# A change to a kernel

A Trainium2 kernel in raw Bass. Each change is traced through the code before it is run; then its result is given, and at the end why.

## The inputs

From the reference program:

~~~python
kernel_name = 'mk_xattn_ffn_d1_seqx_r4_3b887f'
~~~

The reference program's inputs, by name, type and shape:

~~~text
x: float32 [8, 512, 256]
ctx_1024: float32 [8, 1024, 256]
mask_BxS2_bf1: bool [8, 1024]
L0_xattn_Wq: float32 [1024, 256]
L0_xattn_Wkv: float32 [2048, 256]
L0_xattn_Wout: float32 [256, 1024]
L0_xattn_b_out: float32 [256]
L0_ffn_ln1_g: float32 [256]
L0_ffn_ln1_b: float32 [256]
L0_ffn_w1: float32 [1024, 256]
L0_ffn_b1: float32 [1024]
L0_ffn_ln2_g: float32 [1024]
L0_ffn_ln2_b: float32 [1024]
L0_ffn_w2: float32 [256, 1024]
L0_ffn_b2: float32 [256]
~~~

## The kernel

This version passes the check below. Parts that the changes do not touch are left out, as marked.

~~~python
from contextlib import ExitStack
import concourse.bass as bass
from concourse import mybir
ALU = mybir.AluOpType
ACT = mybir.ActivationFunctionType
F32 = mybir.dt.float32
F32R = mybir.dt.float32r
BF16 = mybir.dt.bfloat16
U8 = mybir.dt.uint8
P = 128
B, NQ, NKV, D = 8, 512, 1024, 256
HEADS, DH = 16, 64
QT = NQ // P
DC = D // P
QUAD = 4
PAIR = QUAD // 2
QUADS = HEADS // QUAD
STEPS = B * QUADS
SLOTS = QUAD * QT
KC = NKV // P
NH = NKV // 512
HID = 1024
HC = HID // P
EPS = 1e-5
MASKED = 3e38
LARGEST = 3.4e38
T_LAG, PV_LAG, U_LAG = 6, 7, 8
X_STATS, X_MEAN, X_VAR, X_ADD, X_NORM = 1, 2, 3, 4, 5
UNITS = {0: ("v", 0, 0), 1: ("q", 0, 1), 3: ("k", 0, 2), 4: ("k", 0, 3), 5: ("v", 0, 1), 7: ("v", 0, 2),
         8: ("q", 1, 0), 9: ("v", 0, 3), 11: ("k", 1, 0), 12: ("o", -1, 0), 13: ("k", 1, 1), 15: ("o", -1, 1)}
X_UNIT = 6
RING = [UNITS[s] for s in range(SLOTS) if s in UNITS and UNITS[s][0] != "v"]
PER_QUAD = {"k": 4, "q": 2, "v": 4, "o": 2, "x": 1}
X_AHEAD = QT + 1
WEIGHT_SPLITS = {2: ("wq", 1, 0), 5: ("wk", 1, 0), 7: ("wo", -1, 0), 10: ("wv", 1, 0)}
VALUE_SPLITS = {0: ("us", -1, 0), 8: ("us", -1, 1)}
TILE_SPLITS = {2: [("xn", 0), ("xn", 1)], 6: [("ctx", 0), ("ctx", 1)], 10: [("ctx", 2), ("ctx", 3)]}
RESTS_BY_VECTOR = {2: ("xn", 0), 6: ("ctx", 0), 10: ("ctx", 2)}
RESTS_BY_GPSIMD = {3: ("xn", 1), 7: ("ctx", 1), 11: ("ctx", 3)}
PIECES = {"wo": 1, "wk": 1, "wq": 1, "wv": 1, "us": 2}
TILES_OF = {"xn": 2, "ctx": 4}
WEIGHTS = ("wq", "wk", "wo", "wv")
TILES_IN = [("xn", 0), ("xn", 1), ("ctx", 0), ("ctx", 1), ("ctx", 2), ("ctx", 3)]
RAW = 2
HALVES = 2
CHUNKS = D // DH
KEYS = 256
TOKENS = NQ // HALVES
TILES = 2 * QT
TILES_ALL = B * QT
Y_LEAD, HN_LEAD, YB_LEAD, H_LEAD = 4, 3, 3, 2
TURN_LAG, DOWN_LAG, OUT_LAG = 2, 3, 3
STORE_LAG = 3
PAIRS = B // 2
FEED_AT = {(STEPS - 1, 8): -4, (STEPS - 1, 12): -3, (STEPS, 5): -2, (STEPS, 6): -1, (STEPS, 9): 0,
           (STEPS, 10): 1, (STEPS + 1, 0): 2}
FEED_BESIDE_AT = {**{at: f for at, f in FEED_AT.items() if f != 1}, (STEPS, 13): 1}
FEED_LATER = range(3, TILES_ALL + OUT_LAG)
def step(at):
    return QUADS * at[0] + at[1]
def valid(at, dn):
    return not isinstance(at[0], int) or 0 <= step(at) + dn < STEPS
def wait(eng, sem, i, per, off):
    if isinstance(i, int) and per * i + off <= 0:
        return
    assert isinstance(i, int) or per + off > 0
    eng.wait_ge(sem, per * i + off)
def wait_batch(eng, sem, at, per, off):
    wait(eng, sem, at[0], per, off)
def wait_step(eng, sem, at, per, off):
    wait(eng, sem, at[0], per * QUADS, per * at[1] + off)
def turn(at, dn):
    return (at[1] + dn) % QUADS
def has_job(at, kind, dn):
    return valid(at, dn)
def takes_tiles(at):
    return at[1] == QUADS - 1 and valid(at, 1)
def is_first(at):
    return isinstance(at[0], int) and at[0] < 0
def stand_alone(eng, passed):
    eng.sem_inc(passed, 1)
def wait_for(eng, sem, count):
    if count > 0:
        eng.wait_ge(sem, count)
def tile_ok(f, lag):
    return 0 <= f - lag < TILES_ALL
def stats_ok(f):
    return -Y_LEAD <= f < TILES_ALL
def stats_done(f):
    return f + Y_LEAD + 1
def at_lag(s, lag):
    x = (s - lag) % SLOTS
    return (s - lag) // SLOTS, x // QT, x % QT
def run_loop(eng, body):
    for n in range(-1, STEPS + 2):
        body((n // QUADS, n % QUADS))
class Weights:
    def __init__(self, sb):
        self.t1, self.t2 = sb("t1", [P, DC, HID], F32R), sb("t2", [P, HC, D], F32R)
        self.scale = sb("w_mean", [P, 2])
        self.inv_sq = sb("w2_inv_sq", [P, 1])
        self.two_ones = sb("two_ones", [P, P], F32R)
        self.shift_row = sb("shift_row", [P, D])
def first_stage(nc, x, b_out, w1T, w2T, b1, n2, b2, weights, xnT, y, b1_kept):
    with ExitStack() as ctx:
        sb = lambda name, shape, dt=F32: ctx.enter_context(nc.sbuf_tensor(name, shape, dt))
        sem = lambda name: ctx.enter_context(nc.semaphore(name))
        rows, xn, yrow = sb("n_rows", [P, QT, D]), sb("n_xn", [P, QT, D]), sb("n_y", [P, QT, D])
        xnt = sb("n_xnt", [P, DC, NQ])
        bout, b2_row = sb("n_bout", [P, D]), sb("b2_row", [P, D])
        ident, ones, half = sb("n_ident", [P, P]), sb("n_ones", [P, P]), sb("n_half", [P, QT])
# ... lines 112 to 118 left out
        b1_parts, b1_made = sb("b1_parts", [2, HID], F32R), sem("b1_made")
        ps = ctx.enter_context(nc.psum_tensor("n_ps", [P, DC, NQ], F32))
        sum_ps = ctx.enter_context(nc.psum_tensor("sum_ps", [P, 512], F32))
        n2_ps = ctx.enter_context(nc.psum_tensor("n2_ps", [P, 512], F32))
# ... lines 123 to 128 left out
        with nc.Block() as block:
# ... lines 130 to 183 left out
            def _(act):
                for w, src, dst in ((1, w2_raw, below), (0, w1_raw, above)):
                    act.wait_ge(w_in[w], 16)
                    act.activation(dst[:], src[:], ACT.Abs, accum_out=abs_part[:, w:w + 1]).then_inc(absed, 1)
                act.wait_ge(const, 2)
                act.wait_ge(vec_in, 48)
                for c in range(HC):
                    last = act.activation(n2_cols[:, c], ones[:], ACT.Copy, scale=n2_sb[:, c:c + 1])
                last.then_inc(n2_ready, 1)
                act.wait_ge(turned, 1)
                act.activation(xnt[:], ps[:], ACT.Copy).then_inc(copied, 1)
            @block.vector
            def _(dve):
# ... lines 197 to 212 left out
                def then(ins):
                    ins.then_inc(prep, 1)
                    steps[0] += 1
                    dve.wait_ge(prep, steps[0])
# ... lines 217 to 224 left out
                    dve.tensor_tensor(t[:].rearrange("p c n -> p (c n)"), above[:], below[:], ALU.subtract)\
                        .then_inc(ternary, 1)
                    dve.wait_ge(ternary, 2 - w)
                dve.wait_ge(vec_in, 48)
                then(dve.tensor_scalar(b1_scaled[:], b1_raw[:], w_scale[0:2, 0:1], None, ALU.mult))
                then(dve.tensor_copy(b1_hi[:], b1_scaled[:]))
                then(dve.tensor_tensor(b1_parts[:], b1_scaled[:], b1_hi[:].bitcast(F32), ALU.subtract))
                dve.tensor_copy(b1_parts[0:1], b1_hi[0:1].bitcast(F32)).then_inc(b1_made, 1)
                then(dve.tensor_scalar(weights.two_ones[:], ones[:], 0.0, None, ALU.mult))
                for h in range(HALVES):
                    dve.tensor_copy(weights.two_ones[h * DH:h * DH + 2], ones[h * DH:h * DH + 2])
                dve.tensor_tensor(weights.inv_sq[:], w_scale[:, 1:2], w_scale[:, 1:2], ALU.mult)
                dve.wait_ge(shifted, 1)
                dve.scalar_tensor_tensor(weights.shift_row[:], n2_ps[:, 0:D], w_mean[:, 1:2], b2_row[:],
                                         ALU.mult, ALU.add)
def main_stage(nc, x, b_out, ctxT, mask, wq, wk, wv, wo, xnT, y, g1, n1, g2, weights, b1_kept, out):
    with ExitStack() as ctx:
        sb = lambda name, shape, dt=F32: ctx.enter_context(nc.sbuf_tensor(name, shape, dt))
        sem = lambda name: ctx.enter_context(nc.semaphore(name))
        raw_w = sb("raw_w", [P, 2, 512])
# ... lines 245 to 255 left out
        x_row, x_n, y_row, x_t = (sb(f"x_{n}", [P, D]) for n in ("row", "n", "y", "t"))
        bout, half = sb("bout", [P, D]), sb("half", [P, 1])
        x_stats, x_mv, x_var, x_rstd = sb("x_stats", [P, 6]), sb("x_mv", [P, 2]), sb("x_var", [P, 1]), sb("x_rstd", [P, 1])
        t1, t2, shift_row = weights.t1, weights.t2, weights.shift_row
        half2, g1_sb, n1_sb = sb("half2", [P, 2]), sb("g1_sb", [P, DC]), sb("n1_sb", [P, DC])
        g_stats, y_stats = sb("g_stats", [P, 2, 2, 6]), sb("y_stats", [P, 2, 6])
        mv, var, rstd, neg_mean = sb("f_mv", [P, 2, 2, 2]), sb("f_var", [P, 2, 2]), sb("f_rstd", [P, 4, 2]), sb("neg_mean", [P, 2])
        rowsum, rinv = sb("rowsum", [P, SLOTS]), sb("rinv", [P, SLOTS])
        ident = sb("ident", [P, P])
        s_ps = ctx.enter_context(nc.psum_tensor("s_ps", [P, 2, NH, 512], F32))
        t_ps = ctx.enter_context(nc.psum_tensor("t_ps", [P, 2, NQ], F32))
        m_ps = ctx.enter_context(nc.psum_tensor("m_ps", [P, HALVES, 512], F32))
        early, late = ExitStack(), ctx.enter_context(ExitStack())
        sbe = lambda name, shape, dt=F32: early.enter_context(nc.sbuf_tensor(name, shape, dt))
# ... lines 270 to 282 left out
        sbf = lambda name, shape, dt=F32: late.enter_context(nc.sbuf_tensor(name, shape, dt))
        y_in = sbf("y_in", [P, 2, QT, D])
        hn, ht_hi, ht_lo = sbf("hn", [P, 4, D]), sbf("ht_hi", [P, 2, DC, P], F32R), sbf("ht_lo", [P, 2, DC, P], F32R)
        g2_row, ht = sbf("g2_row", [P, HID]), sbf("ht", [P, 4, DC, P])
        b1_parts = sbf("b1_parts_f", [P, HID], F32R)
        act_out, yb = sbf("act_out", [P, 2, HID]), sbf("yb", [P, 2, QT, D])
        out_sb = sbf("out_sb", [P, 2, QT, D])
        gn, gm = sbf("gn", [P, 2, HID]), sbf("gm", [P, 2, HID])
        gt_hi, gt_lo = sbf("gt_hi", [P, 2, HC, P], F32R), sbf("gt_lo", [P, 2, HC, P], F32R)
        f_ps = s_ps[:].rearrange("p r h n -> p r (h n)")
        h_ps, o_ps = t_ps[:, 0], t_ps[:, 1]
        g_ps = m_ps[:].rearrange("p h (c q) -> p h c q", q=DH)
        def by_token_half(tile):
            return tile.rearrange("p c (h q) -> p h c q", h=HALVES)
        ident0, ident_ready = sem("ident0"), sem("ident_ready")
        bout_in, half_set, x_in = sem("bout_in"), sem("half_set"), sem("x_in")
        x_stat, x_aggr, x_vared, x_rstded = sem("x_stat"), sem("x_aggr"), sem("x_vared"), sem("x_rstded")
        x_normed, y_added = sem("x_normed"), sem("y_added")
        tile_stored = sem("tile_stored")
        loaded = {w: sem(f"loaded_{w}") for w in WEIGHTS}
        piece_in = {(kind, m): sem(f"in_{kind}{m}") for kind, m in TILES_IN}
        split = {k: sem(f"split_{k}") for k in PIECES}
        tile_hi = {k: sem(f"tile_hi_{k}") for k in TILES_OF}
# ... lines 306 to 321 left out
        vec_in, y_in_s, b1_in = sem("f_vec_in"), [sem("y_in_s0"), sem("y_in_s1")], sem("b1_in")
# ... lines 323 to 326 left out
        h_turned, h_taken, h_hi, h_lo = sem("h_turned"), sem("h_taken"), sem("h_hi"), sem("h_lo")
        up, gelued, negated = sem("up"), sem("gelued"), sem("negated")
        gn_ready, gm_ready, g_turned, g_hi, g_lo = (sem(n) for n in ("gn_ready", "gm_ready", "g_turned", "g_hi", "g_lo"))
        down, out_ready, out_stored = sem("down"), sem("out_ready"), [sem("out_stored0"), sem("out_stored1")]
        def units_are_over(eng, kinds):
            for kind in kinds:
                eng.wait_ge(unit[kind], PER_QUAD[kind] * STEPS)
        def unit_to_evacuate(s):
            if (s - 1) % SLOTS not in UNITS:
                return None
            kind, dn, m = UNITS[(s - 1) % SLOTS]
            return kind, dn + (s - 1) // SLOTS, m
        def part(kind, m, k, q):
            if kind == "q":
                return q[:, m, 0].rearrange("p (t n) -> p t n", t=HALVES)
            return k[:, m // 2 * 2:m // 2 * 2 + 2, m % 2 * KEYS:(m % 2 + 1) * KEYS]
        def halves(tile):
            return tile if len(tile.shape) == 3 else tile.rearrange("p (t n) -> p t n", t=HALVES)
        block = ctx.enter_context(nc.Block())
        @block.sync
        def _(sp):
            def of_batch(b):
                return bass.ds(b, 1) if not isinstance(b, int) else slice(b, b + 1)
            def load_weights(at, kind, dn):
                if not valid(at, dn):
                    return
                if kind == "wq":
                    wait_step(sp, split["wo"], at, 2, -2)
                elif kind == "wk":
                    wait_step(sp, split["wv"], at, 2, 2 * dn)
# ... lines 357 to 380 left out
            def load_tile_in(at, kind, m):
# ... lines 382 to 385 left out
                before, m0 = TILES_IN[user]
                wait_batch(sp, tile_split[before, m0], at, 1, 2 if p >= RAW else 1)
                dst = raw_in[:, p % RAW]
                if kind == "xn" and m == 0:
# ... lines 390 to 396 left out
            def load_tile(at):
                if valid(at, 1):
                    wait_step(sp, x_normed, at, 1, 1)
                    wait_step(sp, y_added, at, 1, 1)
                    n = (step(at) + X_AHEAD) % STEPS
                    rows = x.rearrange("b (t p) d -> (b t) p d", p=P)
                    src = rows[n:n + 1] if isinstance(n, int) else rows[bass.ds(n, 1)]
                    sp.dma_start(x_row[:], src.rearrange("o p d -> p (o d)")).then_inc(x_in, 16)
            def store_tile_of_y(at):
                if valid(at, 1):
                    b, t = at[0] + (at[1] + X_AHEAD) // QT, (at[1] + X_AHEAD) % QT
                    wait_step(sp, y_added, at, 1, 2)
                    sp.dma_start(y[of_batch(b), :, t].rearrange("o p d -> p (o d)"), y_row[:]).then_inc(tile_stored, 16)
            def store_tile_of_xn(at):
                if valid(at, 1):
                    b, tile = at[0] + (at[1] + X_AHEAD) // QT, (at[1] + X_AHEAD) % QT
                    t, cols = tile // HALVES, slice(tile % HALVES * P, (tile % HALVES + 1) * P)
                    wait_step(sp, done["x"], at, 1, 2)
                    for h in range(HALVES):
                        first = 0 if h == t else DC
                        sp.dma_start(xnT[of_batch(b), t, :, first:first + DC, cols].rearrange("o p c q -> p (o c) q"),
                                     x_t[h * DH:(h + 1) * DH].rearrange("p (c q) -> p c q", c=DC)).then_inc(tile_stored, 16)
            def double_queries(at, dn, m):
                if not valid(at, dn):
                    return
                wait_step(sp, done["q"], at, PAIR, PAIR * dn + m + 1)
                for t in range(HALVES):
                    own, other = slice(t * DH, (t + 1) * DH), slice((1 - t) * DH, (2 - t) * DH)
                    sp.dma_start(q_both[own, :, m, 1].bitcast(F32), q_both[other, :, m, 0].bitcast(F32))\
                        .then_inc(q_copied[m], 16)
            def load_y(b):
                if b >= 2:
                    sp.wait_ge(hn_ready, QT * (b - 1))
                    sp.wait_ge(yb_ready, QT * (b - 1))
                sp.dma_start(y_in[:, b % 2], y[b]).then_inc(y_in_s[b % 2], 16)
            def store_out(b):
                sp.wait_ge(out_ready, QT * (b + 1))
                sp.dma_start(out[b].rearrange("(t p) d -> p t d", p=P), out_sb[:, b % 2]).then_inc(out_stored[b % 2], 16)
            def start_feed():
                units_are_over(sp, "q")
                for b in range(2):
                    load_y(b)
                units_are_over(sp, "k")
                for dst, src in ((g1_sb[:], g1), (n1_sb[:], n1), (g2_row[:], g2.unsqueeze(0).partition_broadcast(P))):
                    sp.dma_start(dst, src).then_inc(vec_in, 16)
                sp.wait_ge(b1_zeroed, 1)
                for h in range(HALVES):
                    sp.dma_start(b1_parts[h * DH:h * DH + 2].bitcast(F32), b1_kept).then_inc(b1_in, 16)
            def body(at):
                b, q = at
                if step(at) == STEPS:
                    start_feed()
                if step(at) > STEPS:
                    return
                for kind, m in TILES_IN[:RAW]:
                    load_tile_in(at, kind, m)
                load_weights(at, "wq", 1)
                load_tile(at)
                if q == 1:
                    if not (isinstance(b, int) and b == 0):
                        wait_step(sp, done["o"], at, 2, -2)
                        sp.dma_start(y[of_batch(b - 1)].rearrange("o p t d -> p (o t) d"), y_sb[:]).then_inc(y_stored, 16)
                        wait_batch(sp, y_stored, at, 16, 0)
                    sp.dma_start(y_sb[:], y[of_batch(b)].rearrange("o p t d -> p (o t) d")).then_inc(y_loaded, 16)
                if q == QUADS - 1 and valid(at, 1):
                    wait_batch(sp, bias_ready, at, 2, 2)
                    sp.dma_start(mask_raw[:], mask[b + 1:b + 2, :].partition_broadcast(P) if isinstance(b, int)
                                 else mask[bass.ds(b + 1, 1), :].partition_broadcast(P)).then_inc(mask_loaded, 16)
                load_weights(at, "wk", 1)
                if valid(at, 0):
                    double_queries(at, 0, 1)
                for kind, m in TILES_IN[RAW:2 * RAW]:
                    load_tile_in(at, kind, m)
                double_weights(at, "wq")
                load_weights(at, "wo", -1)
                double_weights(at, "wk")
                load_weights(at, "wv", 1)
                store_tile_of_y(at)
                for kind, m in TILES_IN[2 * RAW:]:
                    load_tile_in(at, kind, m)
                store_tile_of_xn(at)
                double_queries(at, 1, 0)
                double_weights(at, "wv")
            sp.dma_start(bout[:], b_out.unsqueeze(0).partition_broadcast(P)).then_inc(bout_in, 16)
            run_loop(sp, body)
            sp.wait_ge(done["o"], 2 * STEPS)
            sp.dma_start(y[B - 1], y_sb[:]).then_inc(y_stored, 16)
            sp.wait_ge(y_stored, 16 * B)
            sp.wait_ge(tile_stored, 16 * 3 * STEPS)
            for b in range(2, B + STORE_LAG):
                if b < B:
# ... lines 488 to 491 left out
        def operands(job):
            kind, _, m = job
            if kind == "us":
                return u_raw[:, m], u_hi[:, m], u_lo[:, m]
            hi, lo = {"wq": (wq_hi[:, 0], wq_lo[:, 0]), "wk": (wk_hi[:, 0], wk_lo[:, 0]),
                      "wv": (wv_hi[:, 0], wv_lo[:, 0]), "wo": (wo_hi, wo_lo)}[kind]
            return raw_w[:, WEIGHTS.index(kind) % 2].rearrange("p (c n) -> p c n", c=DC), hi[:], lo[:]
        def tile_operands(kind, m):
            src = raw_in[:, TILES_IN.index((kind, m)) % RAW]
            if kind == "ctx":
                return src.rearrange("p (c n) -> p c n", c=CHUNKS), ctx_hi[:, m], ctx_lo[:, m]
            return src.rearrange("p (c n) -> p c n", c=DC), xn_hi[:, DC * m:DC * (m + 1)], xn_lo[:, DC * m:DC * (m + 1)]
        def wait_split(eng, at, kind, dn, count):
            wait_step(eng, split[kind], at, 2 * PIECES[kind], count + 2 * PIECES[kind] * dn)
        def wait_tiles(eng, at, kind, dn, count):
            for m in range(count):
                wait_batch(eng, tile_split[kind, m], at, 1, 1 + (at[1] + dn) // QUADS)
        @block.gpsimd
        def _(pool):
# ... lines 511 to 517 left out
            def feed(f):
                if f == -Y_LEAD:
                    pool.wait_ge(half2_set, 1)
                    for kind, m in TILES_IN:
                        pool.wait_ge(tile_split[kind, m], B)
                    pool.tensor_scalar(b1_parts[:], mask_raw[:], 0.0, 0.0, ALU.mult, ALU.mult).then_inc(b1_zeroed, 1)
                if tile_ok(f, 0):
                    if f == 0:
                        pool.wait_ge(vec_in, 48)
                    pool.wait_ge(gn_ready, f + 1)
                    wait_for(pool, g_turned, f - 1)
                    pool.tensor_tensor(gm[:, f % 2], gn[:, f % 2], g2_row[:], ALU.mult).then_inc(gm_ready, 1)
                if tile_ok(f, -H_LEAD):
                    x = f + H_LEAD
                    pool.wait_ge(h_hi, x + 1)
                    pool.tensor_tensor(ht_lo[:, x % 2], ht[:, x % 2], ht_hi[:, x % 2].bitcast(F32),
                                       ALU.subtract).then_inc(h_lo, 1)
                if stats_ok(f):
                    pool.wait_ge(vared, stats_done(f))
# ... lines 537 to 545 left out
            def round_and_rest(at, kind, dn, m):
                src, hi, lo = operands((kind, dn, m))
                if is_first(at):
                    wait_split(pool, at, kind, dn, 2 * m)
                pool.tensor_scalar(hi, src, 1.0, 1.0, ALU.mult, ALU.mult).then_inc(split[kind], 1)
                if not is_first(at):
                    wait_split(pool, at, kind, dn, 2 * m + 1)
                    pool.tensor_tensor(lo, src, hi.bitcast(F32), ALU.subtract).then_inc(split[kind], 1)
            def split_weights(at, kind, dn, m):
                wait_step(pool, loaded[kind], at, 16, 16 * (dn + 1))
                reader = kind[1]
                wait_step(pool, unit[reader], at, PER_QUAD[reader], PER_QUAD[reader] * dn)
                round_and_rest(at, kind, dn, m)
            def split_values(at, kind, dn, m):
                wait_step(pool, u_ready, at, QUAD, QUAD * dn + 2 * (m + 1))
                wait_step(pool, u_half_ready, at, QUAD, QUAD * dn + 2 * (m + 1))
                pool.tensor_tensor(u_raw[:, m], u_raw[:, m], u_half[:], ALU.add).then_inc(u_summed, 1)
                wait_step(pool, u_summed, at, PAIR, PAIR * dn + m + 1)
                if m == 0:
                    wait_step(pool, unit["o"], at, PER_QUAD["o"], PER_QUAD["o"] * dn)
                round_and_rest(at, kind, dn, m)
            def body(at):
                b, q = at
                for s in range(SLOTS):
                    if s in WEIGHT_SPLITS and has_job(at, *WEIGHT_SPLITS[s][:2]):
                        split_weights(at, *WEIGHT_SPLITS[s])
                    if s == 13 and q == QUADS - 1 and valid(at, 1):
                        wait_batch(pool, mask_loaded, at, 16, 32)
                        wait_step(pool, masked, at, SLOTS, 0)
                        pool.tensor_scalar(mask_bias[:, 0], mask_raw[:], -MASKED, MASKED, ALU.mult,
                                           ALU.add).then_inc(bias_ready, 1)
                    if s == 11 and q == 0 and valid(at, 0):
                        wait_step(pool, masked, at, SLOTS, 0)
                        pool.tensor_scalar(mask_bias[:, 1], mask_raw[:], -MASKED, MASKED, ALU.mult,
                                           ALU.add).then_inc(bias_ready, 1)
                    dn, g, j = at_lag(s, 1)
                    if valid(at, dn):
                        t = QT * g + j
                        wait_step(pool, inverted, at, SLOTS, SLOTS * dn + t + 1)
                        tile = probs[:, t % (2 * QT)]
                        pool.tensor_scalar(tile, tile, rinv[:, t:t + 1], 1.0, ALU.mult, ALU.mult).then_inc(normed, 1)
                    todo = unit_to_evacuate(s)
                    if todo and todo[0] in "kq" and valid(at, todo[1]):
                        kind, dn, m = todo
                        wait_step(pool, unit_hi[kind], at, PER_QUAD[kind], PER_QUAD[kind] * dn + m + 1)
                        pool.tensor_tensor(halves(part(kind, m, k_lo, q_lo)), halves(unit_raw[:, RING.index(UNITS[(s - 1) % SLOTS]) % 2]),
                                           halves(part(kind, m, k_hi, q_hi)).bitcast(F32), ALU.subtract)\
                            .then_inc(done[kind], 1)
                    if s in RESTS_BY_GPSIMD and takes_tiles(at) and not is_first(at):
                        kind, m = RESTS_BY_GPSIMD[s]
                        src, hi, lo = tile_operands(kind, m)
                        wait_batch(pool, tile_hi[kind], at, TILES_OF[kind], TILES_OF[kind] + m + 1)
                        pool.tensor_tensor(lo, src, hi.bitcast(F32), ALU.subtract).then_inc(tile_split[kind, m], 1)
                    if s in VALUE_SPLITS and has_job(at, *VALUE_SPLITS[s][:2]):
                        split_values(at, *VALUE_SPLITS[s])
                    if s == X_VAR and valid(at, 1):
                        wait_step(pool, x_vared, at, 1, 2)
                        pool.tensor_tensor(x_rstd[:], x_var[:], half[:], ALU.pow).then_inc(x_rstded, 1)
                    if s == X_ADD and valid(at, 1):
                        if is_first(at):
                            pool.wait_ge(bout_in, 16)
                        wait_step(pool, tile_stored, at, 16 * 3, 16 * 3)
                        pool.tensor_tensor(y_row[:], x_row[:], bout[:], ALU.add).then_inc(y_added, 1)
                    if (step(at), s) in FEED_BESIDE_AT:
                        feed(FEED_BESIDE_AT[step(at), s])
# ... lines 611 to 614 left out
        def _(pe):
            def in_halves(hi, lo, at_hi, at_lo, out, rows_in, rows_with, start, stop):
                for w, v in ((hi, at_hi), (hi, at_lo), (lo, at_hi)):
                    first, final = start and w is hi and v is at_hi, stop and w is lo
                    for t in range(HALVES):
                        rows = slice(t * DH, (t + 1) * DH)
                        last = pe.matmul(out(t), rows_in(w[rows]), rows_with(v[rows]), start=first, stop=final)
                return last
# ... lines 623 to 688 left out
            def ready(at, kind, dn, m):
# ... lines 690 to 703 left out
                elif kind == "o" and m == 0:
                    wait_split(pe, at, "wo", dn, 2)
                    wait_split(pe, at, "us", dn, 4)
            def taken_before(at, s):
# ... lines 708 to 721 left out
            def body(at):
                for s in range(SLOTS):
                    dt, gt, jt = at_lag(s, T_LAG)
                    dv, gv, jv = at_lag(s, PV_LAG)
                    turns = valid(at, dt)
                    if turns:
                        transpose_slot(at, dt, gt, jt)
                    if valid(at, 0):
                        score(at, s)
                    if s in UNITS and valid(at, UNITS[s][1]):
                        kind, dn, m = UNITS[s]
                        taken_before(at, s)
                        ready(at, kind, dn, m)
                        project(kind, m).then_inc(unit[kind], 1)
                    if jv == QT - 1:
                        taken_before(at, s)
                    if s == X_UNIT and valid(at, 1):
                        wait_step(pe, x_normed, at, 1, 2)
                        for c in range(DC):
                            last = pe.transpose(m_ps[:, 1, c * P:(c + 1) * P], x_n[:, c * P:(c + 1) * P], ident[:])
                        last.then_inc(unit["x"], 1)
                    if jv == QT - 1 and valid(at, dv):
                        values(at, dv, gv, turns)
                    if (step(at), s) in FEED_AT:
                        feed(FEED_AT[step(at), s])
            def feed(f):
                if tile_ok(f, 0):
                    if f == 0:
                        pe.wait_ge(exped, STEPS * SLOTS)
                        pe.wait_ge(b1_in, 32)
                    wait_for(pe, gelued, f - 1)
                    for h in range(HALVES):
                        rows = slice(h * DH, (h + 1) * DH)
                        pe.matmul(f_ps[:, f % 2, h * 512:(h + 1) * 512], weights.two_ones[rows],
                                  b1_parts[rows, h * 512:(h + 1) * 512], start=True, stop=False)
                    pe.wait_ge(h_lo, f + 1)
                    for c in range(DC):
                        for part_of_h in (ht_hi, ht_lo):
                            for h in range(HALVES):
                                last = pe.matmul(f_ps[:, f % 2, h * 512:(h + 1) * 512], part_of_h[:, f % 2, c],
                                                 t1[:, c, h * 512:(h + 1) * 512], start=False,
                                                 stop=c == DC - 1 and part_of_h is ht_lo)
                    last.then_inc(up, 1)
                if tile_ok(f, TURN_LAG):
                    x = f - TURN_LAG
                    if x == 0:
                        pe.wait_ge(o_copied, PER_QUAD["o"] * STEPS)
                        pe.wait_ge(o_half, PER_QUAD["o"] * STEPS)
                    pe.wait_ge(gm_ready, x + 1)
                    wait_for(pe, g_lo, x)
                    for c in range(HC):
                        for h in range(HALVES):
                            rows = slice(h * DH, (h + 1) * DH)
                            last = pe.transpose(g_ps[:, h, c], gm[rows, x % 2, c * P:(c + 1) * P], ident[rows, rows])
                    last.then_inc(g_turned, 1)
                if tile_ok(f, -H_LEAD):
                    x = f + H_LEAD
                    if x == 0:
                        pe.wait_ge(taken[0], STEPS * SLOTS)
                    pe.wait_ge(hn_ready, x + 1)
                    wait_for(pe, h_taken, x)
                    for c in range(DC):
                        last = pe.transpose(h_ps[:, c * P:(c + 1) * P], hn[:, x % 4, c * P:(c + 1) * P], ident[:])
                    last.then_inc(h_turned, 1)
                if tile_ok(f, DOWN_LAG):
                    x = f - DOWN_LAG
                    if x == 0:
                        pe.wait_ge(taken[1], STEPS * SLOTS)
                    pe.wait_ge(g_lo, x + 1)
                    wait_for(pe, out_ready, x)
                    for c in range(HC):
# ... lines 793 to 800 left out
        def _(act):
            def evacuate(at, s, kind, dn, m):
# ... lines 803 to 818 left out
                if kind == "o":
                    act.activation(unit_raw[:, place % 2], m_ps[:, 1], ACT.Copy).then_inc(o_copied, 1)
                else:
                    act.activation(halves(unit_raw[:, place % 2]), m_ps[:, :, 0:KEYS], ACT.Copy,
                                   scale=1.0 if kind == "k" else -DH ** -0.5).then_inc(freed[kind], 1)
            def round_unit(at, s, kind, dn, m):
                wait_step(act, freed[kind], at, PER_QUAD[kind], PER_QUAD[kind] * dn + m + 1)
                act.activation(part(kind, m, k_hi, q_hi), halves(unit_raw[:, RING.index(UNITS[(s - 1) % SLOTS]) % 2]),
                               ACT.Copy).then_inc(unit_hi[kind], 1)
            def round_tile(at, kind, m):
                wait_batch(act, piece_in[kind, m], at, 16, 32)
                if kind == "xn":
                    wait_step(act, unit["q"], at, 2, 2)
                else:
                    wait_step(act, unit["k"], at, 4, 4 if m >= DC else 3)
                    wait_step(act, unit["v"], at, 4, m + 1)
                src, hi, lo = tile_operands(kind, m)
                act.activation(hi, src, ACT.Copy).then_inc(tile_hi[kind], 1)
            def take_chunk(at, dn, g, j):
                wait_step(act, turned, at, SLOTS, SLOTS * dn + QT * g + j + 1)
                wait_step(act, pv, at, SLOTS, SLOTS * dn + QT * g + j - 3)
                act.activation(pt[:, j, 0], t_ps[:, 0], ACT.Copy).then_inc(taken[0], 1)
            def body(at):
                for s in range(SLOTS):
                    du, gu, ju = at_lag(s, U_LAG)
                    if s == X_UNIT + 1 and valid(at, 1):
                        wait_step(act, unit["x"], at, 1, 2)
                        wait_step(act, tile_stored, at, 16 * 3, 16 * 3)
                        act.activation(x_t[:], m_ps[:, 1, 0:D], ACT.Copy).then_inc(done["x"], 1)
                    if ju == QT - 1 and valid(at, du):
                        wait_step(act, pv, at, SLOTS, SLOTS * du + QT * (gu + 1))
                        wait_step(act, u_summed, at, PAIR, PAIR * du + gu // 2)
                        own, other = (slice(0, DH), slice(DH, P)) if gu % 2 == 0 else (slice(DH, P), slice(0, DH))
                        act.activation(u_half[own], m_ps[other, 0], ACT.Copy).then_inc(u_half_ready, 1)
                    todo = unit_to_evacuate(s)
                    if todo and valid(at, todo[1]):
                        evacuate(at, s, *todo)
                    dt, gt, jt = at_lag(s, T_LAG)
                    burst = at_lag(s, PV_LAG)[2] == QT - 1
                    if not burst and valid(at, dt):
                        take_chunk(at, dt, gt, jt)
                    de, ge, je = at_lag(s, 1)
                    if valid(at, de):
                        t = QT * ge + je
                        wait_step(act, masked, at, SLOTS, SLOTS * de + t + 1)
                        if je == 0:
                            wait_step(act, turned, at, SLOTS, SLOTS * de + QT * (ge - 1))
                        act.activation(probs[:, t % (2 * QT)], s_ps[:, t % 2], ACT.Exp, bias=low[:, t:t + 1],
                                       scale=-1.0, accum_out=rowsum[:, t:t + 1]).then_inc(exped, 1)
                    if todo and todo[0] in "kq" and valid(at, todo[1]):
                        round_unit(at, s, *todo)
                    for kind, m in TILE_SPLITS.get(s, []) if takes_tiles(at) else ():
                        round_tile(at, kind, m)
                    if burst and valid(at, dt):
                        take_chunk(at, dt, gt, jt)
                    if (step(at), s) in FEED_BESIDE_AT:
                        feed(FEED_BESIDE_AT[step(at), s])
            def feed(f):
                if tile_ok(f, 0):
                    if f == 0:
                        units_are_over(act, "kv")
                    wait_for(act, gn_ready, f - 1)
                    act.wait_ge(up, f + 1)
                    act.activation(act_out[:, f % 2], f_ps[:, f % 2], ACT.Gelu,
                                   scale=weights.scale[:, 0:1]).then_inc(gelued, 1)
                if tile_ok(f, -H_LEAD):
                    x = f + H_LEAD
                    if x == 0:
                        act.wait_ge(vec_in, 48)
                        units_are_over(act, "k")
                    act.wait_ge(h_turned, x + 1)
                    wait_for(act, h_lo, x - 1)
                    for c in range(DC):
                        last = act.activation(ht[:, x % 2, c], h_ps[:, c * P:(c + 1) * P], ACT.Identity,
                                              bias=n1_sb[:, c:c + 1], scale=g1_sb[:, c:c + 1])
                    last.then_inc(h_taken, 1)
                if tile_ok(f, TURN_LAG):
                    x = f - TURN_LAG
                    act.wait_ge(g_turned, x + 1)
                    wait_for(act, down, x - 1)
                    act.activation(by_token_half(gt_hi[:, x % 2]), g_ps, ACT.Copy).then_inc(g_hi, 1)
                if tile_ok(f, 0):
                    act.wait_ge(negated, f + 1)
                    wait_for(act, gm_ready, f - 1)
                    act.activation(gn[:, f % 2], act_out[:, f % 2], ACT.Identity, bias=neg_mean[:, f % 2:f % 2 + 1],
                                   scale=1.0).then_inc(gn_ready, 1)
            run_loop(act, body)
            for f in FEED_LATER:
                feed(f)
        @block.vector
        def _(dve):
            def add_output(at, s, dn, m, half):
                n = PER_QUAD["o"] * dn + m
                dst = y_sb[:, 2 * m:2 * m + 2].rearrange("p t d -> p (t d)")
                if half == 0:
                    wait_step(dve, unit["o"], at, 2, n + 1)
                    if m == 0:
                        wait_batch(dve, y_loaded, at, 16, 16 * ((at[1] + dn) // QUADS + 1))
                    dve.tensor_tensor(dst, m_ps[:, 0], dst, ALU.add).then_inc(o_half, 1)
                else:
                    wait_step(dve, o_half, at, 2, n + 1)
# ... lines 920 to 922 left out
            def take_chunk(at, dn, g, j):
                wait_step(dve, turned, at, SLOTS, SLOTS * dn + QT * g + j + 1)
                wait_step(dve, pv, at, SLOTS, SLOTS * dn + QT * g + j - 3)
                dve.tensor_copy(pt[:, j, 1], t_ps[:, 1]).then_inc(taken[1], 1)
            def body(at):
                for s in range(SLOTS):
                    if is_first(at) and s in WEIGHT_SPLITS and has_job(at, *WEIGHT_SPLITS[s][:2]):
                        kind, dn, m = WEIGHT_SPLITS[s]
                        src, hi, lo = operands((kind, dn, m))
                        wait_split(dve, at, kind, dn, 2 * m + 1)
                        dve.tensor_tensor(lo, src, hi.bitcast(F32), ALU.subtract).then_inc(split[kind], 1)
                    du, gu, ju = at_lag(s, U_LAG)
                    if ju == QT - 1 and valid(at, du):
                        own = slice(0, DH) if gu % 2 == 0 else slice(DH, P)
                        wait_split(dve, at, "us", du - 1, 2 * (gu // 2 + 1))
                        wait_step(dve, pv, at, SLOTS, SLOTS * du + QT * (gu + 1))
                        dve.tensor_copy(u_raw[own, gu // 2], m_ps[own, 0]).then_inc(u_ready, 1)
                    todo = unit_to_evacuate(s)
                    if todo and todo[0] == "o" and valid(at, todo[1]):
                        add_output(at, s, *todo[1:], 0)
                    dt, gt, jt = at_lag(s, T_LAG)
                    burst = at_lag(s, PV_LAG)[2] == QT - 1
                    if not burst and valid(at, dt):
                        take_chunk(at, dt, gt, jt)
                    if valid(at, 0):
                        wait_step(dve, scored, at, SLOTS, s + 1)
                        if s == 0 and at[1] % 2 == 0:
                            wait_batch(dve, bias_ready, at, 2, 1 + at[1] // 2)
                        tile = s_ps[:, s % 2]
                        bias = mask_bias[:, at[1] // 2].rearrange("p (h k) -> p h k", h=NH)
                        dve.tensor_tensor_reduce(out=tile, in0=tile, in1=bias, scale=1.0, scalar=LARGEST,
                                                 op0=ALU.add, op1=ALU.min,
                                                 accum_out=low[:, s:s + 1]).then_inc(masked, 1)
                    de, ge, je = at_lag(s, 1)
                    if valid(at, de):
                        t = QT * ge + je
                        wait_step(dve, exped, at, SLOTS, SLOTS * de + t + 1)
                        dve.reciprocal(rinv[:, t:t + 1], rowsum[:, t:t + 1]).then_inc(inverted, 1)
                    for rests in (RESTS_BY_VECTOR, RESTS_BY_GPSIMD) if is_first(at) else (RESTS_BY_VECTOR,):
                        if s in rests and takes_tiles(at):
                            kind, m = rests[s]
                            src, hi, lo = tile_operands(kind, m)
                            wait_batch(dve, tile_hi[kind], at, TILES_OF[kind], TILES_OF[kind] + m + 1)
                            dve.tensor_tensor(lo, src, hi.bitcast(F32), ALU.subtract).then_inc(tile_split[kind, m], 1)
                    if burst and valid(at, dt):
                        take_chunk(at, dt, gt, jt)
                    if todo and todo[0] == "o" and valid(at, todo[1]):
                        add_output(at, s, *todo[1:], 1)
                    if s == X_STATS and valid(at, 1):
                        wait_step(dve, x_in, at, 16, 32)
                        dve.bn_stats(x_stats[:], x_row[:]).then_inc(x_stat, 1)
                    if s == X_MEAN and valid(at, 1):
                        wait_step(dve, x_stat, at, 1, 2)
                        dve.bn_aggr(x_mv[:], x_stats[:]).then_inc(x_aggr, 1)
                    if s == X_VAR and valid(at, 1):
                        wait_step(dve, x_aggr, at, 1, 2)
                        dve.tensor_scalar(x_var[:], x_mv[:, 1:2], EPS, None, ALU.add).then_inc(x_vared, 1)
                    if s == X_NORM and valid(at, 1):
                        wait_step(dve, unit["x"], at, 1, 1)
                        wait_step(dve, x_rstded, at, 1, 2)
                        dve.tensor_scalar(x_n[:], x_row[:], x_mv[:, 0:1], x_rstd[:, 0:1],
                                          ALU.subtract, ALU.mult).then_inc(x_normed, 1)
                    if (step(at), s) in FEED_BESIDE_AT:
                        feed(FEED_BESIDE_AT[step(at), s])
            def feed(f):
# ... lines 988 to 991 left out
                if stats_ok(f):
# ... lines 993 to 1007 left out
                    last.then_inc(aggr, 1)
                    dve.wait_ge(aggr, stats_done(f))
                    wait_for(dve, rstded, stats_done(f - 2))
                    if tile_ok(f, 0):
                        wait_for(dve, gn_ready, f - 1)
                        dve.tensor_scalar(neg_mean[:, q:q + 1], mv[:, q, 0, 0:1], -1.0, None, ALU.mult).then_inc(negated, 1)
                    dve.tensor_scalar(var[:, q, 0:1], mv[:, q, 0, 1:2], EPS, weights.inv_sq[:, 0:1], ALU.add, ALU.mult)
                    dve.tensor_scalar(var[:, q, 1:2], mv[:, q, 1, 1:2], 1.0 + EPS, EPS * EPS, ALU.mult,
                                      ALU.add).then_inc(vared, 1)
                if tile_ok(f, TURN_LAG):
                    x = f - TURN_LAG
                    dve.wait_ge(g_hi, x + 1)
                    dve.tensor_tensor(by_token_half(gt_lo[:, x % 2]), g_ps, by_token_half(gt_hi[:, x % 2].bitcast(F32)),
                                      ALU.subtract).then_inc(g_lo, 1)
                if tile_ok(f, -H_LEAD):
                    x = f + H_LEAD
                    dve.wait_ge(h_taken, x + 1)
                    wait_for(dve, up, x - 1)
                    dve.tensor_copy(ht_hi[:, x % 2], ht[:, x % 2]).then_inc(h_hi, 1)
                if tile_ok(f, -HN_LEAD):
                    x = f + HN_LEAD
                    if x == 0:
                        units_are_over(dve, "q")
                    dve.wait_ge(rstded, stats_done(f - 1))
                    wait_for(dve, h_turned, x - 3)
                    dve.tensor_scalar(hn[:, x % 4], y_in[:, x // QT % 2, x % QT], mv[:, (f - 1) % 2, 1, 0:1],
                                      rstd[:, (f - 1) % 4, 1:2], ALU.subtract, ALU.mult).then_inc(hn_ready, 1)
                if tile_ok(f, OUT_LAG):
                    x = f - OUT_LAG
                    v, t = x // QT % 2, x % QT
                    dve.wait_ge(down, x + 1)
                    dve.wait_ge(yb_ready, x + 1)
                    dve.wait_ge(rstded, stats_done(x))
                    if x == 0:
                        units_are_over(dve, "v")
                    if t == 0:
                        wait_for(dve, out_stored[v], 16 * (x // TILES))
# ... lines 1045 to 1049 left out
def build(nc, x, ctxT, mask, wq, wk, wv, wo, b_out, g1, n1, w1T, b1, g2, n2, w2T, b2, out):
    xnT = nc.dram_tensor("xn_scratch", (B + 1, HALVES, DH, CHUNKS, TOKENS), F32, kind="Internal").ap()
    b1_kept = nc.dram_tensor("b1_scratch", (2, HID), F32, kind="Internal").ap()
    y = nc.dram_tensor("y_scratch", (B + 1, P, QT, D), F32, kind="Internal").ap()
    with ExitStack() as ctx:
        weights = Weights(lambda name, shape, dt=F32: ctx.enter_context(nc.sbuf_tensor(name, shape, dt)))
        first_stage(nc, x, b_out, w1T, w2T, b1, n2, b2, weights, xnT, y, b1_kept)
        main_stage(nc, x, b_out, ctxT, mask, wq, wk, wv, wo, xnT, y, g1, n1, g2, weights, b1_kept, out)
# ... lines 1058 to 1062 left out
    def quads(w):
        return np.ascontiguousarray(w.reshape(QUADS, cols, DC, P).transpose(0, 3, 2, 1)).reshape(QUADS, P, DC * cols)
    def swapped_above(w):
        heads = quads(w).reshape(QUADS, HALVES, DH, DC, PAIR, 2, DH).copy()
        heads[:, 1] = heads[:, 1, :, :, :, ::-1]
        return heads.reshape(QUADS, P, DC * cols)
    def own_first(a):
        parts = [np.concatenate([a[:, t, :, :, :, t], a[:, t, :, :, :, 1 - t]], axis=3) for t in range(HALVES)]
        return np.stack(parts, axis=1)
# ... lines 1072 to 1092 left out
def kernel(**inputs):
# ... lines 1094 to 1098 left out
    for name, a in lay_out(inputs).items():
        a = np.ascontiguousarray(a)
        arrays[f"in_{name}"] = a
        args.append(nc.dram_tensor(f"in_{name}", a.shape, mybir.dt.from_np(a.dtype), kind="ExternalInput").ap())
    args.append(nc.dram_tensor("out", (B, NQ, D), F32, kind="ExternalOutput").ap())
# ... lines 1104 to 1107 left out
~~~

## The check

Each version is built for the chip and then run in the instruction-level simulator with its race detector on. The run must end, and the outputs must be finite and agree with the reference within bounds. A version can fail by a data race, a semaphore race, a deadlock, NaN or inf, wrong values, a read of memory that it has not written, or a refusal by the build. The simulator fills memory that was never written with NaN and refuses most reads of bytes that still belong to an earlier tile.

## Change 1, to the kernel above

~~~diff
--- before.py
+++ after.py
@@ -33,6 +33,7 @@
 PER_QUAD = {"k": 4, "q": 2, "v": 4, "o": 2, "x": 1}
 X_AHEAD = QT + 1
 WEIGHT_SPLITS = {2: ("wq", 1, 0), 5: ("wk", 1, 0), 7: ("wo", -1, 0), 10: ("wv", 1, 0)}
+WO_LAST_AT = 2
 VALUE_SPLITS = {0: ("us", -1, 0), 8: ("us", -1, 1)}
 TILE_SPLITS = {2: [("xn", 0), ("xn", 1)], 6: [("ctx", 0), ("ctx", 1)], 10: [("ctx", 2), ("ctx", 3)]}
 RESTS_BY_VECTOR = {2: ("xn", 0), 6: ("ctx", 0), 10: ("ctx", 2)}
@@ -52,7 +53,7 @@
 TURN_LAG, DOWN_LAG, OUT_LAG = 2, 3, 3
 STORE_LAG = 3
 PAIRS = B // 2
-FEED_AT = {(STEPS - 1, 8): -4, (STEPS - 1, 12): -3, (STEPS, 5): -2, (STEPS, 6): -1, (STEPS, 9): 0,
+FEED_AT = {(STEPS - 1, 8): -4, (STEPS - 1, 12): -3, (STEPS, 5): -2, (STEPS, 8): -1, (STEPS, 9): 0,
            (STEPS, 10): 1, (STEPS + 1, 0): 2}
 FEED_BESIDE_AT = {**{at: f for at, f in FEED_AT.items() if f != 1}, (STEPS, 13): 1}
 FEED_LATER = range(3, TILES_ALL + OUT_LAG)
@@ -567,7 +568,10 @@
             def body(at):
                 b, q = at
                 for s in range(SLOTS):
-                    if s in WEIGHT_SPLITS and has_job(at, *WEIGHT_SPLITS[s][:2]):
+                    if step(at) == STEPS:
+                        if s == WO_LAST_AT:
+                            split_weights(at, "wo", -1, 0)
+                    elif s in WEIGHT_SPLITS and has_job(at, *WEIGHT_SPLITS[s][:2]):
                         split_weights(at, *WEIGHT_SPLITS[s])
                     if s == 13 and q == QUADS - 1 and valid(at, 1):
                         wait_batch(pool, mask_loaded, at, 16, 32)
@@ -757,10 +761,12 @@
                     pe.wait_ge(h_lo, f + 1)
                     for c in range(DC):
                         for part_of_h in (ht_hi, ht_lo):
-                            for h in range(HALVES):
-                                last = pe.matmul(f_ps[:, f % 2, h * 512:(h + 1) * 512], part_of_h[:, f % 2, c],
-                                                 t1[:, c, h * 512:(h + 1) * 512], start=False,
-                                                 stop=c == DC - 1 and part_of_h is ht_lo)
+                            for crossed in range(2):
+                                for r in range(HALVES):
+                                    rows, h = slice(r * DH, (r + 1) * DH), 1 - r if crossed else r
+                                    last = pe.matmul(f_ps[:, f % 2, h * 512:(h + 1) * 512], part_of_h[rows, f % 2, c],
+                                                     t1[rows, c, h * 512:(h + 1) * 512], start=False,
+                                                     stop=c == DC - 1 and part_of_h is ht_lo and crossed == 1)
                     last.then_inc(up, 1)
                 if tile_ok(f, TURN_LAG):
                     x = f - TURN_LAG
@@ -885,6 +891,7 @@
                     x = f + H_LEAD
                     if x == 0:
                         act.wait_ge(vec_in, 48)
+                        act.activation(neg_mean[:, 0:1], n1_sb[:, 0:1], ACT.Gelu)
                         units_are_over(act, "k")
                     act.wait_ge(h_turned, x + 1)
                     wait_for(act, h_lo, x - 1)
@@ -1014,16 +1021,6 @@
                     dve.tensor_scalar(var[:, q, 0:1], mv[:, q, 0, 1:2], EPS, weights.inv_sq[:, 0:1], ALU.add, ALU.mult)
                     dve.tensor_scalar(var[:, q, 1:2], mv[:, q, 1, 1:2], 1.0 + EPS, EPS * EPS, ALU.mult,
                                       ALU.add).then_inc(vared, 1)
-                if tile_ok(f, TURN_LAG):
-                    x = f - TURN_LAG
-                    dve.wait_ge(g_hi, x + 1)
-                    dve.tensor_tensor(by_token_half(gt_lo[:, x % 2]), g_ps, by_token_half(gt_hi[:, x % 2].bitcast(F32)),
-                                      ALU.subtract).then_inc(g_lo, 1)
-                if tile_ok(f, -H_LEAD):
-                    x = f + H_LEAD
-                    dve.wait_ge(h_taken, x + 1)
-                    wait_for(dve, up, x - 1)
-                    dve.tensor_copy(ht_hi[:, x % 2], ht[:, x % 2]).then_inc(h_hi, 1)
                 if tile_ok(f, -HN_LEAD):
                     x = f + HN_LEAD
                     if x == 0:
@@ -1032,6 +1029,16 @@
                     wait_for(dve, h_turned, x - 3)
                     dve.tensor_scalar(hn[:, x % 4], y_in[:, x // QT % 2, x % QT], mv[:, (f - 1) % 2, 1, 0:1],
                                       rstd[:, (f - 1) % 4, 1:2], ALU.subtract, ALU.mult).then_inc(hn_ready, 1)
+                if tile_ok(f, -H_LEAD):
+                    x = f + H_LEAD
+                    dve.wait_ge(h_taken, x + 1)
+                    wait_for(dve, up, x - 1)
+                    dve.tensor_copy(ht_hi[:, x % 2], ht[:, x % 2]).then_inc(h_hi, 1)
+                if tile_ok(f, TURN_LAG):
+                    x = f - TURN_LAG
+                    dve.wait_ge(g_hi, x + 1)
+                    dve.tensor_tensor(by_token_half(gt_lo[:, x % 2]), g_ps, by_token_half(gt_hi[:, x % 2].bitcast(F32)),
+                                      ALU.subtract).then_inc(g_lo, 1)
                 if tile_ok(f, OUT_LAG):
                     x = f - OUT_LAG
                     v, t = x // QT % 2, x % QT
~~~

### Trace

1. The diff, hunk by hunk.
   - A constant `WO_LAST_AT = 2` is added.
   - `FEED_AT` moves feed -1 from (STEPS, 6) to (STEPS, 8). `FEED_BESIDE_AT` follows, so all engines move.
   - The GpSimd body at step 32 splits wo at slot 2 instead of slot 7. This touches `raw_w[:, 0]`, `wo_hi`, `wo_lo` and `split["wo"]`.
   - PE's up product goes from two 128-row matmuls per (c, part) to four 64-row ones, on both `f_ps` banks of the parity.
   - ACT adds a Gelu from `n1_sb[:, 0:1]` into `neg_mean[:, 0:1]`, with no increment.
   - DVE's feed moves the `gt_lo` and `ht_hi` blocks behind the `hn` block, `ht_hi` first.

2. Does the early wo split lose a job at step 32? STEPS = 8*4 = 32. wq, wk and wv have dn = 1, so `valid` asks 33 < 32 and refuses them. Only wo with dn = -1 (step 31) is valid, and the new branch performs it. At step 33, wo would ask 32 < 32 and is refused. One split remains.

3. Can the wo split at slot 2 starve? It waits for `loaded["wo"]` at 16*32 + 0 = 512 and for `unit["o"]` at 2*32 - 2 = 62.
   - Count 62 is PE's o unit at (31, 15). The "us" split at slot 0 already waits for the same 62.
   - On SP, `start_feed` precedes the last wo load. It needs units q and k (last at (31, 1) and (31, 4)) and `b1_zeroed`, which GpSimd gives in feed(-4) at (31, 8).
   - GpSimd slots 3 to 6 of step 32 hold only feed(-2), at slot 5, and no printed wait of the load needs it.
   - The body of `load_weights` beyond its first lines is left out, so nothing is claimed of it.
   - `wo_hi` is overwritten only after its readers, closed by `wait_step(pool, unit[reader], ...)`.

4. Does feed(-1) at slot 8 block anything?
   - PE's last `values` is at slot 6 (at_lag(6, 7) gives x = 15).
   - ACT's `u_half` and DVE's `u_raw` copies for group 3 are at slot 7 (at_lag(7, 8) gives 15). GpSimd's us split, m = 1, at slot 8 precedes feed(-1) and waits only on those.
   - PE's feed(0) at slot 9 wants `h_lo` 1, from GpSimd's feed(-2), and `hn_ready` 3, from DVE's feed(-1).
   - PE's feed(1) at slot 10 wants `h_lo` 2 from feed(-1), and `hn_ready` 4 and `h_taken` 3 from feed(0). All of these lie before slot 13 on their engines.
   
   No cycle appears.

5. Does DVE's new order deadlock? In feed f, `hn` writes tile f+3 after `rstded` reaches stats_done(f-1) = f+4, which GpSimd's feed f-1 produces. That feed needs `h_hi` f+2, from DVE's feed f-1.
   - f = -3: `hn` tile 0 waits for `rstded` 1.
   - f = -2: `hn` tile 1, then `ht_hi` tile 0 with `h_taken` 1.
   - f = 5: `hn` tile 8 waits for `rstded` 9. `ht_hi` tile 7 waits for `h_taken` 8 and `up` 6. `gt_lo` tile 3 waits for `g_hi` 4.
   - f = 33, tail: `hn` and `ht_hi` are gone; `gt_lo` tile 31 waits for `g_hi` 32.
   
   ACT issues `h_taken` before `g_hi`, so DVE's order matches it. PE in feed f wants `g_lo` f-2 both for turning and for down, which DVE's feed f-1 gives.

6. Are any waits lost with the moved blocks? Each block keeps its own. `hn[:, x % 4]` is guarded by `wait_for(dve, h_turned, x - 3)`. `mv[:, (f - 1) % 2]` was aggregated in feed f-1 behind `dve.wait_ge(aggr, ...)` and is overwritten only by a later DVE stats pass. Nothing becomes unguarded.

7. Is the added Gelu a race on `neg_mean`? It runs in ACT's feed(-2), after `act.wait_ge(vec_in, 48)`, so all three vector loads, n1 among them, have landed. DVE first writes `neg_mean[:, 0:1]` in feed(0). Before that, in feed(-2), DVE waits for `h_taken` 1, which ACT increments on a later activation. The Trainium skill's PSUM page gives ScalarE a strict FIFO queue, and the `ht` group likewise increments on its last activation alone. ACT reads `neg_mean` only after `negated` 1, so the scratch value is replaced first. Operands are [128, 1] fp32 in SBUF, legal for ScalarE.

8. Is the split product complete? For r = 0, 1 and crossed = 0, 1 the pairs (r, h) are (0,0), (1,1), (0,1), (1,0). Each bank receives both row halves of each c and each part. The bias matmuls carry `start=True` over all 128 output partitions and 512 columns. `stop` falls on the crossed pair of the last c, once per bank. The operands start at partitions 0 or 64 on both sides. The arithmetic is right.

9. Which banks do neighbouring matmuls write? `s_ps` is [P, 2, 2, 512] fp32, so each [512] is one 2 KiB bank. For f = 0 these are banks 0 and 1 of `s_ps`. In order:
   - bias: row tile 0 → bank 0, row tile 64 → bank 1
   - c = 0, hi: 0 → bank 0; 64 → bank 1; 0 → bank 1; 64 → bank 0
   - c = 0, lo: 0 → bank 0; 64 → bank 1; and so on
   
   Each uncrossed pair uses two banks. The second and third entries of c = 0, hi are row tile 64 → bank 1, then row tile 0 → bank 1: neighbours on different row tiles in one bank, in all four quadrants.

10. Does PE's queue order separate them? The TensorE page of the Trainium skill says matmuls start and end in program order, but that different row groups run concurrently, about 4 ns apart at the start. Row tile 0 → bank 1 needs row tile 0 free, that is, the first matmul finished streaming. Row tile 64 → bank 1 started after that first one and so ends after it. The two can therefore overlap at the join, both accumulating into bank 1. The PSUM page says different row tiles may not access one bank at the same time, that software must synchronise them, and that doing so raises `PSUM_COLLISION`. No semaphore stands between these matmuls; the only increment is `last.then_inc(up, 1)`.

11. Was this already so before? The old loop used full 128-row matmuls, one row tile. The printed half-row code gives each row half its own bank: the bias writes `h*512`, and the turning writes `g_ps[:, h, c]`. For o, two bank halves are evacuated separately and added by DVE. The crossing is new. The joins recur: crossed 0 to 1, then 64 → bank 0 to 0 → bank 0 at the next part. With two parts and DC = 2 that is seven joins per tile, over 32 tiles.

12. Weighing. The wo split, the feed move, the DVE order and the Gelu scratch close on printed waits. The remaining fault is two row tiles accumulating into one PSUM bank with nothing but queue order between them, first met in PE's feed(0) at (STEPS, 9). The doubt is whether the checker treats in-order TensorE writes to one bank as ordered; if it does, the sums are complete and the version passes. The forecast is a PSUM bank conflict.

Verdict before the run: it fails with a data race (chance of passing: 40 in 100).

### Result

The version failed with a data race.

~~~text
PsumBankConflict: PSUM bank conflict (core 0): PE WRITE(s_ps) and the earlier PE WRITE(s_ps) both use PSUM bank 1, partitions 0-31, and nothing orders them: the earlier instruction is PE instruction #21546 and engine PE is only synchronized with PE instructions through #21532. PSUM collision: two Tensor Engine matmuls from different row tiles (stationary operands at SBUF partitions 64 and 0, tiling mode 64x128) write the same PSUM bank quadrant (partitions 0-127 and 0-127) without ordering. The PE array runs different row tiles of one tiling mode concurrently; on trn2 this is NRT error 1004 (PSUM_COLLISION) at 4 or more fp32 columns per matmul and silently wrong sums at 1-2 columns.
Prior Instruction I-29179 :  PE Matmult out=[dt.float32@s_ps_set+512:[[2048, 128], [1, 512]]] in=[dt.float32r@t1_set+131584:[[2048, 64], [1, 512]], dt.float32r@ht_hi_set+32768:[[512, 64], [1, 128]]] start_tensor_calc=False stop_tensor_calc=False tile_size=(64, 128) tile_position=(64, 0) 
Current Instruction I-29180 :  PE Matmult out=[dt.float32@s_ps_set+512:[[2048, 128], [1, 512]]] in=[dt.float32r@t1_set+512:[[2048, 64], [1, 512]], dt.float32r@ht_hi_set:[[512, 64], [1, 128]]] start_tensor_calc=False stop_tensor_calc=False tile_size=(64, 128) tile_position=(0, 0) 
~~~

## Trying a fix

Steps 9 and 10 found this: I-29179 (row tile 64) and I-29180 (row tile 0) are the first join, on `s_ps` bank 1. A repair that keeps the crossing must supply completion before each bank changes row tile; grouping straight products before crossed ones leaves one such place per tile.

~~~diff
--- before.py
+++ after.py
@@ -328,4 +328,5 @@
         h_turned, h_taken, h_hi, h_lo = sem("h_turned"), sem("h_taken"), sem("h_hi"), sem("h_lo")
         up, gelued, negated = sem("up"), sem("gelued"), sem("negated")
+        up_straight = sem("up_straight")
         gn_ready, gm_ready, g_turned, g_hi, g_lo = (sem(n) for n in ("gn_ready", "gm_ready", "g_turned", "g_hi", "g_lo"))
         down, out_ready, out_stored = sem("down"), sem("out_ready"), [sem("out_stored0"), sem("out_stored1")]
@@ -760,7 +761,7 @@
                                   b1_parts[rows, h * 512:(h + 1) * 512], start=True, stop=False)
                     pe.wait_ge(h_lo, f + 1)
-                    for c in range(DC):
-                        for part_of_h in (ht_hi, ht_lo):
-                            for crossed in range(2):
+                    for crossed in range(2):
+                        for c in range(DC):
+                            for part_of_h in (ht_hi, ht_lo):
                                 for r in range(HALVES):
                                     rows, h = slice(r * DH, (r + 1) * DH), 1 - r if crossed else r
@@ -768,4 +769,7 @@
                                                      t1[rows, c, h * 512:(h + 1) * 512], start=False,
                                                      stop=c == DC - 1 and part_of_h is ht_lo and crossed == 1)
+                        if crossed == 0:
+                            last.then_inc(up_straight, 1)
+                            pe.wait_ge(up_straight, f + 1)
                     last.then_inc(up, 1)
                 if tile_ok(f, TURN_LAG):
~~~

Before the wait, row tile 0 writes only the first bank and row tile 64 only the second, bias included. The last straight matmul's increment covers the earlier ones, since matmuls complete in order; after `up_straight` reaches f + 1 the banks swap once. Reuse two tiles later stands behind `gelued`. Sums differ only in rounding order. One more semaphore is needed; a later fault in the reordered feeds could still show, but their printed waits close. Chance of passing: 87 in 100.

The patched version passed the check.

The run confirms that one completion wait per tile between straight and crossed products is enough for the check; the patched version was not run on a chip. The patch cures the fault, since in the up products each bank changes row tile only behind `up_straight` or `gelued`. It keeps the split and the crossing, but gives up overlap across the swap and the change's order of products. The check found no other fault.

## Why change 1 failed

The deciding rule comes from the message and the PSUM page of the Trainium skill: different row tiles of one tiling mode may not write one bank quadrant without ordering, and TensorE queue order does not supply it. Before the change, one 128-row tile per bank write protected these lines. A chip would be expected to report it too: the page measured an error at four or more fp32 columns, and each matmul here writes 512.

The trace in hindsight. The forecast was right. Steps 9 to 11 decided it: step 9 lists the very pair of the message, step 10 applies the row-tile rule, and step 11's seven joins recount as four inside the groups and three between them.

One slip, without effect: step 4 says the us split at slot 8 "waits only on those", but `split_values` also waits on `u_summed` and `round_and_rest` on `split[kind]`, both GpSimd's own increments.

Step 3 in part, step 5 on where `rstded` is raised, step 6 on `mv` writes and step 11 on the o halves rest on left-out lines. The failing run settles step 12's doubt: the checker does not take TensorE queue order as ordering between different row tiles of one tiling mode on one bank quadrant. The patched version keeps the wo split, the feed move, the DVE order and the Gelu scratch, and it passes. That agrees with the conclusions of steps 2 to 7 for all of them together, though no run tested one alone. Step 8 is borne out only for the same products in the patch's order.

To carry over. When a full-row matmul into one PSUM bank is split into row tiles that accumulate there, list the (row tile, bank) pairs in issue order: two different row tiles of one tiling mode that write one bank quadrant, accumulating or not, need the first one's completion waited for before the second on trn2, since PE program order is not enough.
